# A change to a kernel

A Trainium2 kernel in Tile for eight cores. Each change is traced through the code before it is run; then its result is given, and at the end why.

## The inputs

From the reference program:

~~~python
kernel_name = 'mk_vit_tower_d1_tok_img1024_r4_9f3988'
~~~

The reference program's inputs, by name, type and shape, before any split over the cores:

~~~text
x: bfloat16 [4, 512, 256, 4]
L0_tok_weight: bfloat16 [256, 4]
L0_tok_weighted_sum: bfloat16 [256, 256]
L0_attn_W_qkv: bfloat16 [256, 768]
L0_attn_b_qkv: bfloat16 [768]
L0_attn_W_proj: bfloat16 [256, 256]
L0_attn_b_proj: bfloat16 [256]
L0_ffn_Wr: bfloat16 [256, 8]
L0_ffn_br: bfloat16 [8]
L0_ffn_W1: bfloat16 [8, 256, 1024]
L0_ffn_b1: bfloat16 [8, 1024]
L0_ffn_W2: bfloat16 [8, 1024, 256]
L0_ffn_b2: bfloat16 [8, 256]
~~~

## The kernel

This version passes the check below.

~~~python
import contextlib
import numpy as np
import ml_dtypes
from concourse import mybir
import concourse.bass as bass
from concourse.kernels.custom_comms import mesh
F = mybir.dt.float32
B = mybir.dt.bfloat16
I32 = mybir.dt.int32
AF = mybir.ActivationFunctionType
OP = mybir.AluOpType
AX = mybir.AxisListType
GROUPS = [list(range(8))]
BF = ml_dtypes.bfloat16
def input_shard_spec():
    return {"x": (("core_a", "core_b"), None, None, None)}
def _slopes():
    s = np.array([2.0 ** (-0.5 * (i + 1)) for i in range(16)], np.float32)
    return s.astype(BF).astype(np.float32)
def _constants():
    sl = _slopes()
    iloc = np.arange(256, dtype=np.float32)
    qc = np.zeros((2, 128, 4, 256), np.float32)
    kc = np.zeros((128, 4, 512), np.float32)
    for h in range(16):
        t, r = h // 4, 32 * (h % 4)
        for par in range(2):
            qc[par, r + 16, t, 128:] = sl[h]
            qc[par, r + 17, t, 128:] = -iloc[128:]
            qc[par, r + 18, t, :] = par * sl[h]
            qc[par, r + 19, t, :] = -iloc * par
        kc[r + 16, t, 0:128] = iloc[:128]
        kc[r + 17, t, 0:128] = sl[h]
        kc[r + 18, t, 256:] = iloc - 256
        kc[r + 19, t, 256:] = sl[h]
    p = np.arange(128)
    tri = np.minimum(p[None, :] - p[:, None], 0).astype(np.float32)
    slopes = np.array([2.0 ** (-0.5 * (i + 1)) for i in range(16)])
    decay = np.exp(slopes[None, :, None] * np.minimum(p[:, None, None] - p[None, None, :], 0)).astype(np.float32)
    eye = np.eye(128, dtype=np.float32)
    upper = (p[:, None] < p[None, :]).astype(np.float32)
    iota1 = np.broadcast_to(np.arange(1, 257, dtype=np.float32), (128, 256))
    misc = np.concatenate([eye, tri, upper, iota1], axis=1)
    pmask = np.zeros((8, 128, 8), np.float32)
    for r in range(8):
        pmask[r, :, :r] = 1.0
    onehot = np.zeros((8, 8, 256), np.float32)
    for e in range(8):
        onehot[e, e, :] = 1.0
    return qc, kc, decay, misc, pmask, onehot
def kernel(tc, ins, outs):
    nc = tc.nc
    qc_np, kc_np, se_np, misc_np, pmask_np, oh_np = _constants()
    qc_d = nc.inline_tensor(qc_np.astype(BF), name="c_qc")
    kc_d = nc.inline_tensor(kc_np.astype(BF), name="c_kc")
    se_d = nc.inline_tensor(se_np.astype(BF), name="c_se")
    misc_d = nc.inline_tensor(misc_np.astype(BF), name="c_misc")
    pmask_d = nc.inline_tensor(pmask_np, name="c_pmask")
    oh_d = nc.inline_tensor(oh_np.astype(BF), name="c_oh")
    xin = ins["x"][:, :, :, :].rearrange("b t i d -> (b t) (i d)")
    with (
        tc.tile_pool(name="sb", bufs=1) as sb,
        tc.tile_pool(name="wk", bufs=2) as wk,
        nc.allow_non_contiguous_dma(reason="small bias vectors"),
        contextlib.ExitStack() as phase,
    ):
        pbig = phase.enter_context(tc.tile_pool(name="pbig", bufs=2, space=bass.MemoryType.PSUM))
        psm = phase.enter_context(tc.tile_pool(name="psm", bufs=2, space=bass.MemoryType.PSUM))
        pacc = phase.enter_context(tc.tile_pool(name="pacc", bufs=2, space=bass.MemoryType.PSUM))
        def big(shape, dt=F):
            return pbig.tile(shape, dt, name="big", tag="big")
        def sm(shape, dt=F):
            return psm.tile(shape, dt, name="sm", tag="sm")
        def acc(shape, dt=F):
            return pacc.tile(shape, dt, name="acc", tag="acc")
        ET = mybir.EngineType
        pid = nc.sync.partition_id()
        half = pid % 2
        identt = sb.tile([128, 128], B, name="identt")
        wsb = sb.tile([128, 2, 256], B, name="wsb")
        wsm = sb.tile([128, 2, 4], B, name="wsm")
        xs = [sb.tile([128, 2, 1024], B, name=f"x{hf}") for hf in range(2)]
        wqkv = sb.tile([128, 2, 768], B, name="wqkv")
        qc = sb.tile([128, 4, 256], B, name="qc")
        kc = sb.tile([128, 4, 512], B, name="kc")
        decay = sb.tile([128, 16, 128], B, name="decay")
        misc = sb.tile([128, 640], B, name="misc")
        bv = sb.tile([128, 2], B, name="bv")
        wproj = sb.tile([128, 2, 256], B, name="wproj")
        bproj = sb.tile([1, 256], B, name="bproj")
        br = sb.tile([128, 8], B, name="br")
        wr = sb.tile([128, 2, 8], B, name="wr")
        pmask = sb.tile([128, 8], F, name="pmask")
        b1p = sb.tile([128, 1024], B, name="b1p")
        b2p = sb.tile([128, 256], B, name="b2p")
        ohp = sb.tile([128, 8, 256], B, name="ohp")
        w1 = [sb.tile([128, 2, 1024], B, name=f"w1_{e}") for e in range(8)]
        w2 = [sb.tile([128, 8, 256], B, name=f"w2_{e}") for e in range(8)]
        bqkv = ins["L0_attn_b_qkv"]
        junk = sb.tile([128, 512], B, name="junk")
        brow = sb.tile([1, 2, 16, 32], B, name="brow")
        quarter = sb.tile([1, 2], B, name="quarter")
        nc.vector.memset(junk[:], 0.0)
        nc.vector.memset(brow[:], 0.0)
        nc.vector.memset(quarter[:, 0:1], 0.25)
        nc.vector.memset(quarter[:, 1:2], 1.0)
        wqk = sb.tile([128, 2, 2, 16, 32], B, name="wqk")
        nc.gpsimd.memset(wqk[:], 0.0)
        with tc.manual_schedule(engines={ET.SP}):
            nc.scalar.dma_start(out=identt[:], in_=misc_d[:, 0:128])
            nc.scalar.dma_start(out=wsb[:], in_=ins["L0_tok_weighted_sum"][:, :].rearrange("(b p) i -> p b i", p=128))
            nc.scalar.dma_start(out=wsm[:], in_=ins["L0_tok_weight"][:, :].rearrange("(b p) d -> p b d", p=128))
            for t in range(2):
                nc.sync.dma_start(out=xs[0][:, t, :], in_=xin[bass.ds(half * 256 + t * 128, 128), :])
            nc.sync.dma_start(out=xs[1][:], in_=xin[bass.ds((1 - half) * 256, 256), :].rearrange("(t p) f -> p t f", p=128))
            nc.scalar.dma_start(out=wqkv[:], in_=ins["L0_attn_W_qkv"][:, :].rearrange("(b p) f -> p b f", p=128))
            nc.sync.dma_start(out=qc[:], in_=qc_d[bass.ds(half, 1), :, :, :].rearrange("o p t q -> p (o t) q"))
            nc.scalar.dma_start(out=brow[:, :, :, 0:16], in_=bqkv[0:512].rearrange("(o w h d) -> o w h d", o=1, w=2, d=16))
            nc.sync.dma_start(out=kc[:], in_=kc_d[:, :, :])
            nc.sync.dma_start(out=bv[:], in_=bqkv[512:768].rearrange("(b p) -> p b", p=128))
            nc.sync.dma_start(out=decay[:], in_=se_d[:, :, :])
            nc.sync.dma_start(out=misc[:, 128:640], in_=misc_d[:, 128:640])
            nc.sync.dma_start(out=wproj[:], in_=ins["L0_attn_W_proj"][:, :].rearrange("(b p) f -> p b f", p=128))
            nc.sync.dma_start(out=bproj[:], in_=ins["L0_attn_b_proj"][:].rearrange("(o c) -> o c", o=1))
            nc.sync.dma_start(out=br[:], in_=ins["L0_ffn_br"][:].partition_broadcast(128))
            nc.sync.dma_start(out=wr[:], in_=ins["L0_ffn_Wr"][:, :].rearrange("(b p) e -> p b e", p=128))
            nc.sync.dma_start(out=pmask[:], in_=pmask_d[bass.ds(pid, 1), :, :].rearrange("o p r -> (o p) r"))
            for e in range(8):
                nc.sync.dma_start(out=w1[e][:], in_=ins["L0_ffn_W1"][e, :, :].rearrange("(k p) h -> p k h", p=128))
                nc.sync.dma_start(out=w2[e][:], in_=ins["L0_ffn_W2"][e, :, :].rearrange("(k p) h -> p k h", p=128))
        ident = identt[:]
        upper = misc[:, 256:384]
        iota1 = misc[:, 384:640]
        dg = sb.tile([128, 2, 4, 128], B, name="dg")
        wsmf = sb.tile([128, 2, 4], F, name="wsmf")
        wt_hi = sb.tile([128, 2, 4, 256], B, name="wt_hi")
        wt_lo = sb.tile([128, 2, 4, 256], B, name="wt_lo")
        va = sb.tile([128, 4, 16, 17], B, name="va")
        mhalf = sb.tile([128, 2], F, name="mhalf")
        bqkf = sb.tile([128, 2, 4], F, name="bqkf")
        hnT = sb.tile([128, 2, 512], B, name="hnT")
        hres = sb.tile([128, 2, 256], F, name="hres")
        qa = sb.tile([128, 4, 256], B, name="qa")
        ka = sb.tile([128, 4, 512], B, name="ka")
        wflat = wqk[:].rearrange("p c w h d -> p c w (h d)")
        wbb = sb.tile([128, 2, 128], B, name="wbb")
        oT = [sb.tile([128, 2, 256], B, name=f"oT{i}") for i in range(2)]
        osb = [sb.tile([128, 2, 256], B, name=f"osb{i}") for i in range(2)]
        eye2 = sb.tile([128, 2, 256], B, name="eye2")
        ones = sb.tile([128, 128], B, name="ones")
        avg = sb.tile([128, 128], B, name="avg")
        identf = sb.tile([128, 128], F, name="identf")
        wrc = sb.tile([128, 2, 8], F, name="wrc")
        wrs = sb.tile([128, 2, 2, 8], B, name="wrs")
        wpT = sb.tile([128, 2, 256], B, name="wpT")
        wpr = sb.tile([128, 2, 8], F, name="wpr")
        wprs = sb.tile([128, 2, 2, 8], B, name="wprs")
        hrT = sb.tile([128, 2, 256], F, name="hrT")
        def token_weights(ib, ob, ps):
            nc.tensor.matmul(ps, wsb[:, ob, ib * 128:(ib + 1) * 128], dg[:, ob], start=True, stop=True)
            return wt_hi[:, ib, :, ob * 128:(ob + 1) * 128], wt_lo[:, ib, :, ob * 128:(ob + 1) * 128]
        xT = {}
        def turn_x(hf, t, copy):
            xp = (sm if hf == 0 else acc)([128, 8, 128], B)
            for ib in range(2):
                for d in range(4):
                    src = xs[hf][:, t, :].rearrange("p (b i d) -> p b i d", b=2, d=4)[:, ib, :, d]
                    nc.tensor.transpose(xp[:, ib * 4 + d, :], src, ident)
            xT[hf, t] = sb.tile([128, 8, 128], B, name=f"xT{hf}{t}")
            copy(xT[hf, t][:], xp[:])
        hps, hns = {}, {}
        stat = {}
        def tokens(hf, t, pool):
            hp = pool([128, 256])
            hps[hf, t] = hp
            for c in range(8):
                nc.tensor.matmul(hp[:], xT[hf, t][:, c, :], wt_hi[:, c // 4, c % 4, :], start=(c == 0), stop=(c == 7), skip_group_check=True)
        def moments(hf, t):
            hp = hps[hf, t]
            st = wk.tile([128, 6], F, name="st")
            mv = wk.tile([128, 2], F, name="mv")
            rstd = wk.tile([128, 1], F, name="rstd")
            nc.vector.bn_stats(st[:], hp[:])
            nc.vector.bn_aggr(mv[:], st[:])
            nc.vector.tensor_scalar(rstd[:], mv[:, 1:2], 1e-5, None, op0=OP.add)
            nc.gpsimd.tensor_tensor(rstd[:], rstd[:], mhalf[:, 0:1], op=OP.pow)
            stat[hf, t] = mv, rstd
        def normal(hf, t):
            hp, (mv, rstd) = hps[hf, t], stat[hf, t]
            hn = wk.tile([128, 256], B, name="hn")
            nc.vector.tensor_scalar(hn[:], hp[:], mv[:, 0:1], rstd[:], op0=OP.subtract, op1=OP.mult)
            hns[hf, t] = hn
        def turn_h(hf, t):
            tp = (big if hf == 0 else sm)([128, 2, 128], B)
            for cb in range(2):
                nc.tensor.transpose(tp[:, cb, :], hns[hf, t][:, cb * 128:(cb + 1) * 128], ident)
            c0 = hf * 256 + t * 128
            nc.vector.tensor_copy(hnT[:, :, c0:c0 + 128], tp[:])
        def queries(t, pool=sm):
            ps = pool([128, 256])
            for cb in range(2):
                nc.tensor.matmul(ps[:], wflat[:, cb, 0, t * 128:(t + 1) * 128], hnT[:, cb, 0:256], start=(cb == 0), stop=(cb == 1))
            nc.vector.scalar_tensor_tensor(qa[:, t, :], ps[:], bqkf[:, 0, t:t + 1], qc[:, t, :], op0=OP.add, op1=OP.add)
        def keys(hf, t, pool=sm):
            ps = pool([128, 256])
            cs = slice(hf * 256, hf * 256 + 256)
            for cb in range(2):
                nc.tensor.matmul(ps[:], wflat[:, cb, 1, t * 128:(t + 1) * 128], hnT[:, cb, cs], start=(cb == 0), stop=(cb == 1))
            nc.vector.scalar_tensor_tensor(ka[:, t, cs], ps[:], bqkf[:, 1, t:t + 1], kc[:, t, cs], op0=OP.add, op1=OP.add)
        def values(hf):
            ps = sm([128, 2, 256])
            for t in range(2):
                for cb in range(2):
                    c0 = hf * 256 + t * 128
                    nc.tensor.matmul(ps[:, t, :], hnT[:, cb, c0:c0 + 128], wqkv[:, cb, 512:768], start=(cb == 0), stop=(cb == 1))
            nc.scalar.copy(va[:, hf * 2:hf * 2 + 2, :, 0:16], ps[:].rearrange("p t (h d) -> p t h d", d=16))
        pv = []
        pts = {}
        def router_weights():
            ps = sm([128, 8])
            for cb in range(2):
                nc.tensor.matmul(ps[:], avg[:], wr[:, cb, :], start=(cb == 0), stop=(cb == 1))
            for cb in range(2):
                nc.vector.tensor_tensor(wrc[:, cb, :], wr[:, cb, :], ps[:], op=OP.subtract)
            nc.vector.tensor_copy(wrs[:, :, 0, :], wrc[:])
            nc.vector.tensor_tensor(wrs[:, :, 1, :], wrc[:], wrs[:, :, 0, :], op=OP.subtract)
            tp = sm([128, 2, 256], B)
            for a in range(2):
                for b in range(2):
                    nc.tensor.transpose(tp[:, b, a * 128:(a + 1) * 128], wproj[:, a, b * 128:(b + 1) * 128], ident)
            nc.vector.tensor_copy(wpT[:], tp[:])
        def router_fold():
            ps = sm([128, 2, 8])
            for a in range(2):
                for b in range(2):
                    for i in range(2):
                        nc.tensor.matmul(ps[:, a, :], wpT[:, b, a * 128:(a + 1) * 128], wrs[:, b, i, :], start=(b == 0 and i == 0), stop=(b == 1 and i == 1))
            nc.vector.tensor_copy(wpr[:], ps[:])
            nc.vector.tensor_copy(wprs[:, :, 0, :], wpr[:])
            nc.vector.tensor_tensor(wprs[:, :, 1, :], wpr[:], wprs[:, :, 0, :], op=OP.subtract)
        def residual(t):
            hp = hps[0, t]
            for c in range(8):
                nc.tensor.matmul(hp[:], xT[0, t][:, c, :], wt_lo[:, c // 4, c % 4, :], start=False, stop=False, skip_group_check=True)
            for cb in range(2):
                nc.tensor.matmul(hp[:], bv[:, cb:cb + 1].to_broadcast([128, 128]), wproj[:, cb, :], start=False, stop=False, skip_group_check=True)
            nc.tensor.matmul(hp[:], ones[0:1, :], bproj[:], start=False, stop=True, skip_group_check=True)
            nc.scalar.copy(hres[:, t, :], hp[:])
        def residual_turn():
            for cb in range(2):
                tp = sm([128, 2, 128])
                for q in range(2):
                    nc.tensor.transpose(tp[:, q, :], hres[:, q, cb * 128:(cb + 1) * 128], identf[:])
                nc.vector.tensor_copy(hrT[:, cb, :], tp[:].rearrange("p q t -> p (q t)"))
        def scores(hf, pair):
            t, g = pair // 2, (pair % 2) * 2
            pt = sb.tile([128, 2, 2, 256], B, name=f"pt{hf}{pair}", tag="pt", bufs=6)
            ps = big([128, 2, 2, 256])
            for k in range(2):
                for a in range(2):
                    r = 32 * (g + a)
                    nc.tensor.matmul(ps[:, a, k, :], ka[r:r + 32, t, (hf * 2 + k) * 128:(hf * 2 + k + 1) * 128], qa[r:r + 32, t, :], start=True, stop=True, tile_position=(r, 0))
            nc.scalar.activation(pt[:], ps[:], AF.Exp)
            pts[hf, pair] = pt
        def fade(pair):
                pt = pts[0, pair]
                dgl = pt[:].rearrange("p a k (s q) -> p a (k s) q", q=128)[:, :, 0::3, :]
                nc.gpsimd.tensor_tensor(dgl, dgl, decay[:, pair * 2:pair * 2 + 2, :].unsqueeze(2).to_broadcast([128, 2, 2, 128]), op=OP.mult)
        def weighted(hf, pair):
            pt = pts[hf, pair]
            for a in range(2):
                h = pair * 2 + a
                for q in range(2):
                    for k in range(2):
                        if len(pv) < 2:
                            pv.append(acc([128, 16, 17]))
                        nc.tensor.matmul(pv[q][:, h, :], pt[:, a, k, q * 128:(q + 1) * 128], va[:, hf * 2 + k, h, :], start=(hf == 0 and h == 0 and k == 0), stop=(hf == 1 and k == 1), skip_group_check=True)
        with tc.manual_schedule(engines={ET.PE, ET.DVE, ET.Activation, ET.Pool}):
            wu = big([128, 512])
            for i in range(9):
                nc.tensor.matmul(wu[:], junk[:, 0:128], junk[:], start=True, stop=True)
            nc.gpsimd.memset(mhalf[:], -0.5)
            nc.vector.tensor_copy(wsmf[:], wsm[:])
            for ob in range(2):
                for d in range(4):
                    if ob == 1 and d >= 2:
                        nc.gpsimd.tensor_scalar(dg[:, ob, d, :], ident, wsmf[:, ob, d:d + 1], 0.0, op0=OP.mult, op1=OP.add)
                    else:
                        nc.vector.tensor_scalar(dg[:, ob, d, :], ident, wsmf[:, ob, d:d + 1], None, op0=OP.mult)
            lows = []
            for ob in range(2):
                for ib in range(2):
                    ps = (big, acc)[ob]([128, 512])
                    hi, lo = token_weights(ib, ob, ps[:])
                    if ib == 0:
                        nc.scalar.copy(hi, ps[:])
                    else:
                        nc.vector.tensor_copy(hi, ps[:])
                    lows.append((lo, ps, hi))
            turn_x(0, 0, nc.vector.tensor_copy)
            turn_x(0, 1, nc.scalar.copy)
            for lo, ps, hi in lows[2:]:
                nc.vector.tensor_tensor(lo, ps[:], hi, op=OP.subtract)
            nc.gpsimd.memset(va[:, :, :, 16:17], 1.0)
            for cb in range(2):
                nc.gpsimd.tensor_scalar(wqk[:, cb, 0, :, 0:16], wqkv[:, cb, 0:256].rearrange("p (h d) -> p h d", d=16), 0.25, 0.0, op0=OP.mult, op1=OP.add)
                nc.gpsimd.tensor_copy(wqk[:, cb, 1, :, 0:16], wqkv[:, cb, 256:512].rearrange("p (h d) -> p h d", d=16))
            nc.gpsimd.memset(ones[:], 1.0)
            tokens(0, 0, sm)
            moments(0, 0)
            bp = acc([128, 2, 4])
            for w_ in range(2):
                for t in range(4):
                    nc.tensor.matmul(bp[:, w_, t:t + 1], brow[:, w_, t * 4:(t + 1) * 4, :], quarter[:, w_:w_ + 1], start=True, stop=True)
            nc.scalar.copy(bqkf[:], bp[:])
            tokens(0, 1, sm)
            turn_x(1, 0, nc.scalar.copy)
            turn_x(1, 1, nc.scalar.copy)
            moments(0, 1)
            normal(0, 0)
            nc.vector.tensor_tensor(lows[0][0], lows[0][1][:], lows[0][2], op=OP.subtract)
            normal(0, 1)
            nc.vector.tensor_tensor(lows[1][0], lows[1][1][:], lows[1][2], op=OP.subtract)
            nc.gpsimd.memset(avg[:], 1.0 / 256.0)
            nc.gpsimd.tensor_copy(identf[:], ident)
            nc.gpsimd.memset(wbb[:], 0.0)
            nc.gpsimd.memset(eye2[:], 0.0)
            for i in range(2):
                nc.gpsimd.tensor_copy(eye2[:, i, i * 128:(i + 1) * 128], ident)
                nc.gpsimd.memset(oT[i][:], 0.0)
                nc.gpsimd.memset(osb[i][:], 0.0)
            nc.gpsimd.memset(b1p[:], 0.0)
            nc.gpsimd.memset(b2p[:], 0.0)
            nc.gpsimd.memset(ohp[:], 0.0)
            nc.sync.dma_start(out=b1p[0:8, :], in_=ins["L0_ffn_b1"][:, :])
            nc.sync.dma_start(out=b2p[0:8, :], in_=ins["L0_ffn_b2"][:, :])
            nc.sync.dma_start(out=ohp[0:8, :, :], in_=oh_d[:, :, :])
            turn_h(0, 0)
            tokens(1, 0, acc)
            turn_h(0, 1)
            queries(0, big)
            keys(0, 0, big)
            scores(0, 0)
            moments(1, 0)
            scores(0, 1)
            residual(0)
            residual(1)
            queries(1)
            keys(0, 1)
            tokens(1, 1, acc)
            values(0)
            normal(1, 0)
            moments(1, 1)
            queries(2)
            keys(0, 2)
            scores(0, 2)
            normal(1, 1)
            fade(0)
            turn_h(1, 0)
            scores(0, 3)
            fade(1)
            queries(3)
            keys(0, 3)
            turn_h(1, 1)
            weighted(0, 0)
            scores(0, 4)
            fade(2)
            keys(1, 0)
            weighted(0, 1)
            scores(0, 5)
            fade(3)
            values(1)
            weighted(0, 2)
            scores(0, 6)
            fade(4)
            keys(1, 1)
            weighted(0, 3)
            scores(0, 7)
            fade(5)
            keys(1, 2)
            weighted(0, 4)
            scores(1, 0)
            fade(6)
            keys(1, 3)
            weighted(0, 5)
            scores(1, 1)
            fade(7)
            weighted(0, 6)
            scores(1, 2)
            weighted(1, 0)
            router_weights()
            scores(1, 3)
            weighted(0, 7)
            weighted(1, 1)
            scores(1, 4)
            weighted(1, 2)
            router_fold()
            scores(1, 5)
            weighted(1, 3)
            residual_turn()
            scores(1, 6)
            weighted(1, 4)
            scores(1, 7)
            weighted(1, 5)
            weighted(1, 6)
            weighted(1, 7)
        h2 = sb.tile([128, 2, 256], F, name="h2")
        xnb = sb.tile([128, 2, 256], B, name="xnb")
        st2 = sb.tile([128, 2, 6], F, name="st2")
        mv2 = sb.tile([128, 2, 2], F, name="mv2")
        rstd2 = sb.tile([128, 2], F, name="rstd2")
        lg = sb.tile([128, 2, 8], F, name="lg")
        rs = sb.tile([128, 2, 16], F, name="rs")
        y = sb.tile([128, 2, 256], B, name="y")
        yT = [sb.tile([128, 2, 128], B, name=f"yT{q}") for q in range(2)]
        okm = sb.tile([128, 32], F, name="okm")
        okc = sb.tile([128, 1], F, name="okc")
        okb = sb.tile([128, 1], B, name="okb")
        bad = sb.tile([1, 4], I32, name="bad")
        pp = [None, None]
        def project():
            for q in range(2):
                nc.vector.reciprocal(rs[:, q, :], pv[q][:, :, 16])
                nc.vector.tensor_tensor(y[:, q, :].rearrange("p (h d) -> p h d", d=16), pv[q][:, :, 0:16], rs[:, q, :].unsqueeze(2).to_broadcast([128, 16, 16]), op=OP.mult)
                tp = big([128, 2, 128], B)
                for cb in range(2):
                    nc.tensor.transpose(tp[:, cb, :], y[:, q, cb * 128:(cb + 1) * 128], ident)
                if q == 0:
                    nc.scalar.copy(yT[q][:], tp[:])
                else:
                    nc.vector.tensor_copy(yT[q][:], tp[:])
            for q in range(2):
                for cb in range(2):
                    nc.tensor.matmul(pp[q][:], yT[q][:, cb, :], wproj[:, cb, :], start=(cb == 0), stop=(cb == 1))
        def exact_attention():
            for h in range(16):
                t, r = h // 4, 32 * (h % 4)
                for q in range(2):
                    ps = big([128, 512])
                    nc.tensor.matmul(ps[:], qa[r:r + 32, t, q * 128:(q + 1) * 128], ka[r:r + 32, t, :], start=True, stop=True, tile_position=(r, 0))
                    dia = ps[:, q * 128:(q + 1) * 128]
                    nc.vector.scalar_tensor_tensor(dia, misc[:, 128:256], 2.0 ** (-0.5 * (h + 1)), dia, op0=OP.mult, op1=OP.add)
                    mx = wk.tile([128, 1], F, name="mx")
                    nc.vector.reduce_max(mx[:], ps[:], axis=AX.X)
                    nc.vector.tensor_scalar(mx[:], mx[:], -1.0, None, op0=OP.mult)
                    pe = sb.tile([128, 512], B, name="pe", tag="pt", bufs=6)
                    nc.scalar.activation(pe[:], ps[:], AF.Exp, bias=mx[:])
                    tp = big([128, 4, 128], B)
                    for k in range(4):
                        nc.tensor.transpose(tp[:, k, :], pe[:, k * 128:(k + 1) * 128], ident)
                    pq = sb.tile([128, 4, 128], B, name="pq", tag="pt", bufs=6)
                    nc.vector.tensor_copy(pq[:], tp[:])
                    for k in range(4):
                        nc.tensor.matmul(pv[q][:, h, :], pq[:, k, :], va[:, k, h, :], start=(k == 0), stop=(k == 3))
        ET = mybir.EngineType
        with tc.manual_schedule(engines={ET.PE, ET.DVE, ET.Activation, ET.Pool}):
            lp = sm([128, 3, 8])
            for q in range(2):
                pp[q] = (sm, acc)[0]([128, 256]) if q == 0 else big([128, 256])
            project()
            nc.vector.tensor_scalar(okm[:], rs[:].rearrange("p q h -> p (q h)"), 1e-15, None, op0=OP.is_ge)
            nc.vector.scalar_tensor_tensor(okm[:], rs[:].rearrange("p q h -> p (q h)"), 1e15, okm[:], op0=OP.is_le, op1=OP.mult, accum_out=okc[:])
            nc.vector.tensor_copy(okb[:], okc[:])
            nc.tensor.matmul(lp[:, 2, 0:1], ones[:], okb[:], start=True, stop=True)
            nc.vector.tensor_scalar(bad[:, 0:1], lp[0:1, 2, 0:1], 4095.5, None, op0=OP.is_lt)
        flag = nc.values_load(bad[0:1, 0:1], min_val=0, max_val=1, skip_runtime_bounds_check_because="a comparison gives 0 or 1")
        with tc.If(flag > 0):
            exact_attention()
            project()
        with tc.manual_schedule(engines={ET.PE, ET.DVE, ET.Activation, ET.Pool}):
            for q in range(2):
                for cb in range(2):
                    nc.tensor.matmul(lp[:, q, :], hrT[:, cb, q * 128:(q + 1) * 128], wrc[:, cb, :], start=(cb == 0), stop=False)
                for cb in range(2):
                    for i in range(2):
                        nc.tensor.matmul(lp[:, q, :], yT[q][:, cb, :], wprs[:, cb, i, :], start=False, stop=(cb == 1 and i == 1))
            for q in range(2):
                nc.vector.tensor_tensor(h2[:, q, :], pp[q][:], hres[:, q, :], op=OP.add)
                nc.vector.bn_stats(st2[:, q, :], h2[:, q, :])
            for q in range(2):
                nc.vector.bn_aggr(mv2[:, q, :], st2[:, q, :])
            nc.vector.tensor_scalar(rstd2[:], mv2[:, :, 1], 1e-5, None, op0=OP.add)
            nc.gpsimd.tensor_tensor(rstd2[:], rstd2[:], mhalf[:, 0:2], op=OP.pow)
            for q in range(2):
                nc.vector.scalar_tensor_tensor(lg[:, q, :], lp[:, q, :], rstd2[:, q:q + 1], br[:], op0=OP.mult, op1=OP.add)
        top = sb.tile([128, 2, 8], F, name="top")
        ntop = sb.tile([128, 2], F, name="ntop")
        ex = sb.tile([128, 2, 8], F, name="ex")
        sel = sb.tile([128, 2, 8], B, name="sel")
        wts = sb.tile([128, 2, 8], F, name="wts")
        wsum = sb.tile([128, 2], F, name="wsum")
        for q in range(2):
            nc.vector.max(top[:, q, :], lg[:, q, :])
            nc.vector.tensor_scalar(sel[:, q, :], lg[:, q, :], top[:, q, 1:2], None, op0=OP.is_ge)
        for q in range(2):
            nc.vector.tensor_scalar(xnb[:, q, :], h2[:, q, :], mv2[:, q, 0:1], rstd2[:, q:q + 1], op0=OP.subtract, op1=OP.mult)
        nc.vector.tensor_scalar(ntop[:], top[:, :, 0], -1.0, None, op0=OP.mult)
        for q in range(2):
            nc.scalar.activation(ex[:, q, :], lg[:, q, :], AF.Exp, bias=ntop[:, q:q + 1])
        rk = sm([128, 3, 8])
        nc.tensor.matmul(rk[:, 0, :], upper, sel[:, 0, :], start=True, stop=True)
        nc.tensor.matmul(rk[:, 1, :], ones[:], sel[:, 0, :], start=True, stop=False)
        nc.tensor.matmul(rk[:, 1, :], upper, sel[:, 1, :], start=False, stop=True)
        nc.tensor.matmul(rk[:, 2, :], ones[:], sel[:, 0, :], start=True, stop=False)
        nc.tensor.matmul(rk[:, 2, :], ones[:], sel[:, 1, :], start=False, stop=True)
        rank1 = sb.tile([128, 2, 8], F, name="rank1")
        cnt = sb.tile([128, 8], F, name="cnt")
        cnti = sb.tile([1, 16], I32, name="cnti")
        big2 = sb.tile([1, 8], F, name="big2")
        nc.vector.tensor_scalar(cnti[:, 0:8], rk[0:1, 2, :], 1.0, None, op0=OP.max)
        nc.vector.tensor_scalar(big2[:], rk[0:1, 2, :], 128.0, 255.0, op0=OP.is_gt, op1=OP.mult)
        nc.vector.tensor_scalar(cnti[:, 8:16], big2[:], 1.0, None, op0=OP.add)
        nc.vector.tensor_copy(cnt[:], rk[:, 2, :])
        nc.vector.scalar_tensor_tensor(rank1[:], rk[:, 0:2, :], 1.0, sel[:], op0=OP.add, op1=OP.mult)
        cnt_all = sb.tile([128, 8, 8], F, name="cnt_all")
        mesh.tile_mesh_allgather_device(tc, cnt_all[:], cnt[:], "R p f -> S p R f", replica_groups=GROUPS)
        warm = sb.tile([1, 1], F, name="warm")
        nc.scalar.activation(warm[:], ex[0:1, 1, 0:1], AF.Gelu)
        phase.close()
        for q in range(2):
            nc.vector.scalar_tensor_tensor(wts[:, q, :], ex[:, q, :], 1.0, sel[:, q, :], op0=OP.mult, op1=OP.mult, accum_out=wsum[:, q:q + 1])
        nc.vector.reciprocal(wsum[:], wsum[:])
        nc.vector.tensor_tensor(wts[:], wts[:], wsum[:].unsqueeze(2).to_broadcast([128, 2, 8]), op=OP.mult)
        pm = phase.enter_context(tc.tile_pool(name="pm", bufs=1, space=bass.MemoryType.PSUM, reuse_waits="tile"))
        regs = {}
        for name, eng, et in (("pe", nc.tensor, ET.PE), ("act", nc.scalar, ET.Activation), ("dve", nc.vector, ET.DVE)):
            k = 8 if name == "act" else 16
            _, vals = nc.values_load_multi_w_load_instructions(cnti[0:1, 0:k], engines=[et], min_val=1, max_val=256, skip_runtime_bounds_check_because="counts of 256 tokens, raised to at least 1")
            r = [eng.shape_register(e) for e in range(k)]
            for e in range(0, 8, 4):
                if name == "pe":
                    eng.move_shape(r[e:e + 4], [[(1, vals[i])] for i in range(e, e + 4)])
                else:
                    eng.move_shape(r[e:e + 4], [[(1, vals[i]), (256, 2)] for i in range(e, e + 4)])
                if name != "act":
                    eng.move_shape(r[8 + e:12 + e], [[(1, vals[8 + i])] for i in range(e, e + 4)])
            regs[name] = r
        pn, an, dn = regs["pe"], regs["act"], regs["dve"]
        wb = sb.tile([128, 2, 128], F, name="wb")
        S = sb.tile([128, 8, 2, 256], B, name="S")
        SW = sb.tile([128, 8, 2, 256], B, name="SW")
        ST = sb.tile([128, 8, 3, 128], B, name="ST")
        xgs = [sb.tile([128, 2, 256], B, name=f"xgs{i}") for i in range(2)]
        gT = [sb.tile([128, 8, 256], B, name=f"gT{i}") for i in range(2)]
        def select(e):
            for t in range(2):
                nc.vector.tensor_scalar(S[:, e, t, :], iota1, rank1[:, t, e:e + 1], None, op0=OP.is_equal)
        def weigh(e):
            for t in range(2):
                nc.vector.tensor_scalar(SW[:, e, t, :], S[:, e, t, :], wb[:, t, e:e + 1], None, op0=OP.mult)
        select(0)
        select(1)
        tmp = sb.tile([128, 8, 8], F, name="tmp")
        base = sb.tile([128, 8], F, name="base")
        nc.vector.tensor_tensor(tmp[:], cnt_all[:].rearrange("p r e -> p e r"), pmask[:].unsqueeze(1).to_broadcast([128, 8, 8]), op=OP.mult)
        nc.vector.reduce_sum(base[:], tmp[:], axis=AX.X)
        gr = sb.tile([128, 2, 8], F, name="gr")
        nc.vector.tensor_tensor(gr[:], rank1[:], base[:].unsqueeze(1).to_broadcast([128, 2, 8]), op=OP.add)
        nc.vector.scalar_tensor_tensor(wb[:, :, 0:8], gr[:], 512.0, wts[:], op0=OP.is_le, op1=OP.mult)
        nc.gpsimd.tensor_copy(wbb[:, :, 0:8], wb[:, :, 0:8])
        fin = pm.tile([128, 2, 256], F, name="fin")
        state = {}
        def gather(e):
            xg = pm.tile([128, 2, 256], F, name="xg", tag="xg")
            for cb in range(2):
                for t in range(2):
                    nc.tensor.matmul(xg[:, cb, :].shape_from_register(pn[e]), xnb[:, t, cb * 128:(cb + 1) * 128], S[:, e, t, :].shape_from_register(pn[e]), start=(t == 0), stop=(t == 1))
            nc.vector.tensor_copy(xgs[e % 2][:].shape_from_register(dn[e]), xg[:].shape_from_register(dn[e]))
        def first(e):
            for u in range(4):
                hp = pm.tile([128, 2, 256], F, name="hp", tag="hp", bufs=3)
                for k in range(2):
                    hb = u * 2 + k
                    o = hp[:, k, :].shape_from_register(pn[e])
                    nc.tensor.matmul(o, b1p[:, hb * 128:(hb + 1) * 128], ohp[:, e, :].shape_from_register(pn[e]), start=True, stop=False)
                    for cb in range(2):
                        nc.tensor.matmul(o, w1[e][:, cb, hb * 128:(hb + 1) * 128], xgs[e % 2][:, cb, :].shape_from_register(pn[e]), start=False, stop=(cb == 1))
                nc.scalar.activation(gT[e % 2][:, u * 2:(u + 1) * 2, :].shape_from_register(an[e]), hp[:].shape_from_register(an[e]), AF.Gelu)
        def flip(e):
            sp = pm.tile([128, 3, 128], B, name="sp", tag="sp")
            for i, (t, s) in enumerate(((0, 0), (1, 0), (1, 1))):
                nc.tensor.transpose(sp[:, i, :], SW[:, e, t, s * 128:(s + 1) * 128], ident)
            nc.scalar.copy(ST[:, e], sp[:])
        def second(e):
            op_ = pm.tile([128, 2, 256], F, name="op", tag="op")
            for cb in range(2):
                for hb in range(8):
                    nc.tensor.matmul(op_[:, cb, :].shape_from_register(pn[e]), w2[e][:, hb, cb * 128:(cb + 1) * 128], gT[e % 2][:, hb, :].shape_from_register(pn[e]), start=(hb == 0), stop=(hb == 7))
            nc.vector.tensor_copy(oT[e % 2][:].shape_from_register(dn[e]), op_[:].shape_from_register(dn[e]))
        def turn(e):
            tr = pm.tile([128, 2, 256], F, name="tr", tag="tr")
            o_ = oT[e % 2]
            for cb in range(2):
                nc.tensor.matmul(tr[:, 0, cb * 128:(cb + 1) * 128], o_[:, cb, 0:128], ident, start=True, stop=True)
            for cb in range(2):
                nc.tensor.matmul(tr[:, 1, :].shape_from_register(pn[8 + e]), o_[:, cb, 128:256], eye2[:, cb, :].shape_from_register(pn[8 + e]), start=(cb == 0), stop=(cb == 1))
            nc.vector.tensor_copy(osb[e % 2][:, 0, :], tr[:, 0, :])
            nc.vector.tensor_copy(osb[e % 2][:, 1, :].shape_from_register(dn[8 + e]), tr[:, 1, :].shape_from_register(dn[8 + e]))
        def combine(e):
            os_ = osb[e % 2]
            nc.tensor.matmul(fin[:, 0, :], ST[:, e, 0, :], os_[:, 0, :], start=(e == 0), stop=False, skip_group_check=True)
            nc.tensor.matmul(fin[:, 1, :], ST[:, e, 1, :], os_[:, 0, :], start=False, stop=False, skip_group_check=True)
            nc.tensor.matmul(fin[:, 1, :].shape_from_register(pn[8 + e]), ST[:, e, 2, :], os_[:, 1, :].shape_from_register(pn[8 + e]), start=False, stop=(e == 7), skip_group_check=True)
        wTp = sb.tile([128, 2, 128], B, name="wTp")
        with tc.manual_schedule(engines={ET.PE, ET.DVE}):
            gather(0)
            for i in range(10):
                if i < 8:
                    first(i)
                if i < 6:
                    select(i + 2)
                if 1 <= i < 9:
                    weigh(i - 1)
                if i < 7:
                    gather(i + 1)
                if i >= 2:
                    turn(i - 2)
                if 1 <= i < 9:
                    second(i - 1)
                if 1 <= i < 9:
                    flip(i - 1)
                if i >= 2:
                    combine(i - 2)
                if i == 4:
                    tp = pm.tile([128, 2, 128], B, name="sp", tag="sp")
                    for t in range(2):
                        nc.tensor.transpose(tp[:, t, :], wbb[:, t, :], ident)
                    nc.scalar.copy(wTp[:], tp[:])
                if i == 5:
                    for t in range(2):
                        nc.tensor.matmul(fin[:, t, :], wTp[:, t, :], b2p[:], start=False, stop=False, skip_group_check=True)
        res = sb.tile([128, 2, 256], B, name="res")
        nc.vector.tensor_tensor(res[:], fin[:], h2[:], op=OP.add)
        every = sb.tile([128, 8, 512], B, name="every")
        mesh.tile_mesh_allgather_device(tc, every[:], res[:].rearrange("p t c -> p (t c)"), "R p f -> S p R f", replica_groups=GROUPS)
        nc.sync.dma_start(
            out=outs[0][:, :, :].rearrange("b t c -> (b t) c").rearrange("(r t p) c -> p (r t) c", t=2, p=128),
            in_=every[:].rearrange("p r (t c) -> p (r t) c", t=2),
        )
~~~

## The check

Each version is built for the chip and then run in the instruction-level simulator with its race detector on. The run must end, and the outputs must be finite and agree with the reference within bounds. A version can fail by a data race, a semaphore race, a deadlock, NaN or inf, wrong values, a read of memory that it has not written, or a refusal by the build. The simulator fills memory that was never written with NaN and refuses most reads of bytes that still belong to an earlier tile. Tile gives a tile its slot at its first write; tiles of one tag take their slots in the order in which the code first writes them, while other ready work may be reordered; a deadlock over slots is found when the kernel is built. The race detector takes semaphore waits and drains, with what follows from them, as order. Queue order serves between TensorE's matmuls and transposes, except in the row-tile case below; on another engine it does not order a compute instruction's write after an earlier compute instruction's read, whatever the distance. It also counts as data races, when nothing orders them, two engines on one PSUM bank and 32-partition quadrant, reads included; two matmuls from different row tiles of one tiling mode into one bank and quadrant; and two Pool instructions in which different Q7 cores both read or both write the same 16 partitions, the cores being counted from each operand's start partition. A wait on an engine's compute instruction covers its earlier compute instructions. Most reads of SBUF or PSUM bytes last written under another tensor's name are refused, padding included.

## Change 1, to the kernel above

~~~diff
--- before.py
+++ after.py
@@ -156,6 +156,7 @@
         wpr = sb.tile([128, 2, 8], F, name="wpr")
         wprs = sb.tile([128, 2, 2, 8], B, name="wprs")
         hrT = sb.tile([128, 2, 256], F, name="hrT")
+        lres = sb.tile([128, 2, 8], F, name="lres")
         def token_weights(ib, ob, ps):
             nc.tensor.matmul(ps, wsb[:, ob, ib * 128:(ib + 1) * 128], dg[:, ob], start=True, stop=True)
             return wt_hi[:, ib, :, ob * 128:(ob + 1) * 128], wt_lo[:, ib, :, ob * 128:(ob + 1) * 128]
@@ -252,6 +253,12 @@
                 for q in range(2):
                     nc.tensor.transpose(tp[:, q, :], hres[:, q, cb * 128:(cb + 1) * 128], identf[:])
                 nc.vector.tensor_copy(hrT[:, cb, :], tp[:].rearrange("p q t -> p (q t)"))
+        def residual_logits():
+            ps = sm([128, 2, 8])
+            for q in range(2):
+                for cb in range(2):
+                    nc.tensor.matmul(ps[:, q, :], hrT[:, cb, q * 128:(q + 1) * 128], wrc[:, cb, :], start=(cb == 0), stop=(cb == 1))
+            nc.vector.tensor_copy(lres[:], ps[:])
         def scores(hf, pair):
             t, g = pair // 2, (pair % 2) * 2
             pt = sb.tile([128, 2, 2, 256], B, name=f"pt{hf}{pair}", tag="pt", bufs=6)
@@ -402,6 +409,7 @@
             weighted(1, 4)
             scores(1, 7)
             weighted(1, 5)
+            residual_logits()
             weighted(1, 6)
             weighted(1, 7)
         h2 = sb.tile([128, 2, 256], F, name="h2")
@@ -410,6 +418,7 @@
         mv2 = sb.tile([128, 2, 2], F, name="mv2")
         rstd2 = sb.tile([128, 2], F, name="rstd2")
         lg = sb.tile([128, 2, 8], F, name="lg")
+        lgc = sb.tile([128, 2, 8], F, name="lgc")
         rs = sb.tile([128, 2, 16], F, name="rs")
         y = sb.tile([128, 2, 256], B, name="y")
         yT = [sb.tile([128, 2, 128], B, name=f"yT{q}") for q in range(2)]
@@ -418,10 +427,14 @@
         okb = sb.tile([128, 1], B, name="okb")
         bad = sb.tile([1, 4], I32, name="bad")
         pp = [None, None]
-        def project():
+        def project(check):
             for q in range(2):
                 nc.vector.reciprocal(rs[:, q, :], pv[q][:, :, 16])
                 nc.vector.tensor_tensor(y[:, q, :].rearrange("p (h d) -> p h d", d=16), pv[q][:, :, 0:16], rs[:, q, :].unsqueeze(2).to_broadcast([128, 16, 16]), op=OP.mult)
+            if check:
+                nc.vector.tensor_scalar(okm[:], rs[:].rearrange("p q h -> p (q h)"), 1e-15, None, op0=OP.is_ge)
+                nc.vector.scalar_tensor_tensor(okm[:], rs[:].rearrange("p q h -> p (q h)"), 1e15, okm[:], op0=OP.is_le, op1=OP.mult, accum_out=okc[:])
+            for q in range(2):
                 tp = big([128, 2, 128], B)
                 for cb in range(2):
                     nc.tensor.transpose(tp[:, cb, :], y[:, q, cb * 128:(cb + 1) * 128], ident)
@@ -429,9 +442,27 @@
                     nc.scalar.copy(yT[q][:], tp[:])
                 else:
                     nc.vector.tensor_copy(yT[q][:], tp[:])
+            if check:
+                nc.vector.tensor_copy(okb[:], okc[:])
             for q in range(2):
                 for cb in range(2):
-                    nc.tensor.matmul(pp[q][:], yT[q][:, cb, :], wproj[:, cb, :], start=(cb == 0), stop=(cb == 1))
+                    nc.tensor.matmul(pp[q], yT[q][:, cb, :], wproj[:, cb, :], start=(cb == 0), stop=(cb == 1))
+            if check:
+                nc.tensor.matmul(okp, ones[:], okb[:], start=True, stop=True)
+            for q in range(2):
+                for cb in range(2):
+                    for i in range(2):
+                        nc.tensor.matmul(lp[:, q, :], yT[q][:, cb, :], wprs[:, cb, i, :], start=(cb == 0 and i == 0), stop=(cb == 1 and i == 1))
+            for q in range(2):
+                nc.vector.tensor_tensor(h2[:, q, :], pp[q], hres[:, q, :], op=OP.add)
+                nc.vector.bn_stats(st2[:, q, :], h2[:, q, :])
+                if q == 0 and check:
+                    nc.vector.tensor_scalar(bad[:, 0:1], lp[0:1, 2, 0:1], 4095.5, None, op0=OP.is_lt)
+            for q in range(2):
+                nc.vector.bn_aggr(mv2[:, q, :], st2[:, q, :])
+            nc.vector.tensor_scalar(rstd2[:], mv2[:, :, 1], 1e-5, None, op0=OP.add)
+            nc.vector.tensor_tensor(lgc[:], lp[:, 0:2, :], lres[:], op=OP.add)
+            nc.gpsimd.tensor_tensor(rstd2[:], rstd2[:], mhalf[:, 0:2], op=OP.pow)
         def exact_attention():
             for h in range(16):
                 t, r = h // 4, 32 * (h % 4)
@@ -452,37 +483,19 @@
                     nc.vector.tensor_copy(pq[:], tp[:])
                     for k in range(4):
                         nc.tensor.matmul(pv[q][:, h, :], pq[:, k, :], va[:, k, h, :], start=(k == 0), stop=(k == 3))
-        ET = mybir.EngineType
         with tc.manual_schedule(engines={ET.PE, ET.DVE, ET.Activation, ET.Pool}):
             lp = sm([128, 3, 8])
-            for q in range(2):
-                pp[q] = (sm, acc)[0]([128, 256]) if q == 0 else big([128, 256])
-            project()
-            nc.vector.tensor_scalar(okm[:], rs[:].rearrange("p q h -> p (q h)"), 1e-15, None, op0=OP.is_ge)
-            nc.vector.scalar_tensor_tensor(okm[:], rs[:].rearrange("p q h -> p (q h)"), 1e15, okm[:], op0=OP.is_le, op1=OP.mult, accum_out=okc[:])
-            nc.vector.tensor_copy(okb[:], okc[:])
-            nc.tensor.matmul(lp[:, 2, 0:1], ones[:], okb[:], start=True, stop=True)
-            nc.vector.tensor_scalar(bad[:, 0:1], lp[0:1, 2, 0:1], 4095.5, None, op0=OP.is_lt)
+            ps = sm([128, 2, 256])
+            pp = [ps[:, 0, :], ps[:, 1, :]]
+            okp = lp[:, 2, 0:1]
+            project(True)
         flag = nc.values_load(bad[0:1, 0:1], min_val=0, max_val=1, skip_runtime_bounds_check_because="a comparison gives 0 or 1")
         with tc.If(flag > 0):
             exact_attention()
-            project()
+            project(False)
         with tc.manual_schedule(engines={ET.PE, ET.DVE, ET.Activation, ET.Pool}):
             for q in range(2):
-                for cb in range(2):
-                    nc.tensor.matmul(lp[:, q, :], hrT[:, cb, q * 128:(q + 1) * 128], wrc[:, cb, :], start=(cb == 0), stop=False)
-                for cb in range(2):
-                    for i in range(2):
-                        nc.tensor.matmul(lp[:, q, :], yT[q][:, cb, :], wprs[:, cb, i, :], start=False, stop=(cb == 1 and i == 1))
-            for q in range(2):
-                nc.vector.tensor_tensor(h2[:, q, :], pp[q][:], hres[:, q, :], op=OP.add)
-                nc.vector.bn_stats(st2[:, q, :], h2[:, q, :])
-            for q in range(2):
-                nc.vector.bn_aggr(mv2[:, q, :], st2[:, q, :])
-            nc.vector.tensor_scalar(rstd2[:], mv2[:, :, 1], 1e-5, None, op0=OP.add)
-            nc.gpsimd.tensor_tensor(rstd2[:], rstd2[:], mhalf[:, 0:2], op=OP.pow)
-            for q in range(2):
-                nc.vector.scalar_tensor_tensor(lg[:, q, :], lp[:, q, :], rstd2[:, q:q + 1], br[:], op0=OP.mult, op1=OP.add)
+                nc.vector.scalar_tensor_tensor(lg[:, q, :], lgc[:, q, :], rstd2[:, q:q + 1], br[:], op0=OP.mult, op1=OP.add)
         top = sb.tile([128, 2, 8], F, name="top")
         ntop = sb.tile([128, 2], F, name="ntop")
         ex = sb.tile([128, 2, 8], F, name="ex")
~~~

### Trace

1. Hunks in order.
 - New SBUF tile `lres` [128,2,8] fp32.
 - New `residual_logits()`: an `sm` PSUM tile [128,2,8], four fp32 matmuls, and a DVE copy to `lres`. It is called between `weighted(1, 5)` and `weighted(1, 6)`.
 - New SBUF tile `lgc` [128,2,8] fp32.
 - `project(check)`: both `rs`/`y` halves come first, the `okm`/`okc` check goes in the middle, and the `okp` matmul, `lp` logits, `h2`, statistics, `lgc` and `pow` follow.
 - Second `ET` removed. `pp` becomes two halves of one `sm` tile `ps` [128,2,256]; `okp = lp[:, 2, 0:1]`.
 - The block after the `If` keeps only `lg` from `lgc`, `rstd2` and `br`.

2. Names. `project` reads `pp`, `lp` and `okp` as closure variables. All three are assigned in `kernel` before `project(True)`, and `pp = [ps[:, 0, :], ps[:, 1, :]]` rebinds the same outer variable. `h2`, `st2`, `mv2`, `rstd2` and `lgc` are created above the definition. `ET` is already bound at the top of `kernel`. The reused outer name `ps` changes no closure, since the inner functions assign their own. These close.

3. SBUF space. The large tiles leave little room, so bytes per partition are added with small tiles rounded to 32. From `identt` to `wqk`: 105152. From `dg` to `hrT`: 32736, giving 137888. `xT`: 8192, giving 146080. `pt`, 6 x 2048: 158368. `h2` to `bad`: 5664, giving 164032. `top` to `warm`: 768, giving 164800. `wb` to `gT`: 33280, giving 198080. `tmp`, `base`, `gr`, `wTp`, `res`, `every`: 10080, giving 208160. `wk` twice 640: 209440. The new `lres` and `lgc` add 64 each: 209568. The usable 208 KiB is about 212,800, so about 3,200 remain by this sum. Any staging inside the mesh helper is not printed.

4. PSUM space and slots. `pbig` has tiles up to 4 KiB, twice: 4 banks. `psm` and `pacc` have 2 each, 8 in all. The new `ps` is 2 x 256 x 4 = 2048 bytes, exactly one bank, so `sm` does not grow. First writes in `sm` near the end: `residual_turn` cb 0, cb 1, the `residual_logits` tile, then `pp`'s `ps` (its matmuls precede `okp`), then `lp`, then `rk`. With two slots, the logits tile waits for the first `hrT` copy, `ps` for the second, and `lp` for the `lres` copy. All three are DVE copies issued earlier. `rk` waits for the last reads of `ps`, the `h2` additions, which come ahead of `lg` and `sel`. No cycle appears.

5. Does placing `lp`'s and `ps`'s last accesses inside the `If` strand their slots? `rk` after the `If` needs `ps`'s slot. Its matmuls consume `sel`, made from `lg`, which reads `lgc`, so data order already puts them after both copies of `project`. The block is scheduled as one unit, and Tile tracks the accessors on either side. The printed lines show no wait that only the skipped path could satisfy.

6. Accumulation in `ps`. The order is `pp[0]` cb 0 start, cb 1 stop, then `pp[1]` cb 0 start, cb 1 stop. The second start clears written-bits across the bank, but the first group is complete, and the Trainium skill's PSUM page says only bits are cleared, not data. `pp[0]` keeps its sum. In `lp`: `okp` is a single start/stop, then q=0 has four matmuls with start at (0,0) and stop at (1,1), then q=1 the same. No group is open when another starts. `residual_logits` is alike: q=0 with cb 0,1, then q=1.

7. Bank conflicts. Could DVE read `pp[0]` while PE writes `pp[1]`? Both `pp` groups come before `h2`'s addition in program order, and Tile orders two engines on one bank of one tensor, so the first addition waits for the last `pp` matmul. The read of `lp[0:1, 2, 0:1]` for `bad` sits after all eight logits matmuls and waits for them as well. `lp` and `ps` are separate tiles in separate banks, so PE on `lp` beside DVE on `ps` does not collide. No row tiles enter these banks: contraction is 128 for every new matmul, whereas `scores` uses `big`.

8. Data before the first read. `hrT` is written in full by `residual_turn` (cb 0 and 1, 256 columns each), called after `scores(1, 5)`/`weighted(1, 3)` and before `residual_logits`. `wrc` and `wprs` come from `router_weights` and `router_fold`, both earlier. `lres` is written in all 2 x 8 columns. `lp[:, 0:2, :]` is written on both q. `okb` is copied from `okc` before the `okp` matmul.

9. Engine order inside `project(True)`. DVE: two `reciprocal`/`y` pairs, `okm`, `okc`, `yT[1]` copy, `okb`, then the `h2` work. PE: four transposes, `pp`, `okp`, `lp`. Activation supplies `yT[0]`. DVE's `yT[1]` copy waits on transposes needing only `y` and free `big` slots; `h2` waits on PE, whose last needs (`yT`, `okb`) precede it on DVE. Every wait points backwards.

10. Operands. `h2` takes PSUM plus SBUF, and `lgc` takes PSUM `lp` plus SBUF `lres`: one PSUM tensor input each, as the VectorE rule requires. Pool's `pow` touches only SBUF `rstd2` and `mhalf`, all starting at partition 0, so its Q7 cores stay on their own partitions. fp32 `hrT` with fp32 `wrc` have matching types.

11. The taken `If`. `exact_attention` rewrites `pv`; `project(False)` recomputes `rs`, `y`, `yT`, `pp`, `lp[:, 0:2]`, `h2`, statistics, `lgc` and `rstd2` from scratch. `rstd2` is refilled by DVE from `mv2` before the in-place power, so it is not raised twice. `lres` depends only on the residual and stays valid. The `big` tag is easier: `pp[1]` no longer holds one of its slots.

12. Values. The old sum accumulated residual logits and projected logits in one PSUM group; the new one adds two fp32 results and then does `lgc * rstd2 + br`. The same terms appear, differing only in rounding order.

13. Forecast: no fault is certain on any schedule. The riskiest new access is DVE reading `pp[0]` in a bank PE also fills with `pp[1]`; it closes with the loop placing all `pp` matmuls before `nc.vector.tensor_tensor(h2[:, q, :], pp[q], hres[:, q, :], op=OP.add)`, which Tile orders by bank. What stays open is small: unseen staging against about 3,200 spare bytes, and slot release across the `If`.

Verdict before the run: it passes the check (chance of passing: 86 in 100).

### Result

The version passed the check.

## Why change 1 passed

A near version deadlocked:

~~~text
concourse.bass_interp.DeadlockException: Deadlock detected!
Tile acc_815 (needed by I-835, InstMatmult from kernel.py::451) is waiting for a slot of tag 'acc' (without tag= or offset=, a tile's tag is its name) of pool 'pacc' (bufs=2); all of that tag's slots are held by acc_513, acc_515.
If the tiles on a line above must be live at the same time, raise bufs= for their tag or give some of them another tag.
Core 0, ins I-836, InstMatmult from kernel.py::455 deadlocked waiting for instruction I-835, InstMatmult from kernel.py::451 to start in instruction I-836
[cut]
~~~

From that version to this one:

~~~diff
--- before.py
+++ after.py
@@ -447,7 +447,7 @@
             for q in range(2):
                 for cb in range(2):
-                    nc.tensor.matmul(pp[q][:], yT[q][:, cb, :], wproj[:, cb, :], start=(cb == 0), stop=(cb == 1))
+                    nc.tensor.matmul(pp[q], yT[q][:, cb, :], wproj[:, cb, :], start=(cb == 0), stop=(cb == 1))
             if check:
-                nc.tensor.matmul(okp[:], ones[:], okb[:], start=True, stop=True)
+                nc.tensor.matmul(okp, ones[:], okb[:], start=True, stop=True)
             for q in range(2):
                 for cb in range(2):
@@ -455,12 +455,12 @@
                         nc.tensor.matmul(lp[:, q, :], yT[q][:, cb, :], wprs[:, cb, i, :], start=(cb == 0 and i == 0), stop=(cb == 1 and i == 1))
             for q in range(2):
-                nc.vector.tensor_tensor(h2[:, q, :], pp[q][:], hres[:, q, :], op=OP.add)
+                nc.vector.tensor_tensor(h2[:, q, :], pp[q], hres[:, q, :], op=OP.add)
                 nc.vector.bn_stats(st2[:, q, :], h2[:, q, :])
                 if q == 0 and check:
-                    nc.vector.tensor_scalar(bad[:, 0:1], okp[0:1, :], 4095.5, None, op0=OP.is_lt)
+                    nc.vector.tensor_scalar(bad[:, 0:1], lp[0:1, 2, 0:1], 4095.5, None, op0=OP.is_lt)
             for q in range(2):
                 nc.vector.bn_aggr(mv2[:, q, :], st2[:, q, :])
             nc.vector.tensor_scalar(rstd2[:], mv2[:, :, 1], 1e-5, None, op0=OP.add)
-            nc.vector.tensor_tensor(lgc[:], lp[:], lres[:], op=OP.add)
+            nc.vector.tensor_tensor(lgc[:], lp[:, 0:2, :], lres[:], op=OP.add)
             nc.gpsimd.tensor_tensor(rstd2[:], rstd2[:], mhalf[:, 0:2], op=OP.pow)
         def exact_attention():
@@ -485,8 +485,8 @@
                         nc.tensor.matmul(pv[q][:, h, :], pq[:, k, :], va[:, k, h, :], start=(k == 0), stop=(k == 3))
         with tc.manual_schedule(engines={ET.PE, ET.DVE, ET.Activation, ET.Pool}):
-            lp = sm([128, 2, 8])
-            pp[0] = sm([128, 256])
-            pp[1] = big([128, 256])
-            okp = acc([128, 1])
+            lp = sm([128, 3, 8])
+            ps = sm([128, 2, 256])
+            pp = [ps[:, 0, :], ps[:, 1, :]]
+            okp = lp[:, 2, 0:1]
             project(True)
         flag = nc.values_load(bad[0:1, 0:1], min_val=0, max_val=1, skip_runtime_bounds_check_because="a comparison gives 0 or 1")
~~~

The easiest place to break was where the check's count and the two projection halves get PSUM. Both `acc` slots hold the attention sums `pv[0]` and `pv[1]`. These are read by `project(True)` and again, after `exact_attention()` rewrites them, by `project(False)` inside the `If`. Neither slot is released before that block, so no further `acc` tile can be first written ahead of it.

The passing code asks for none. `okp = lp[:, 2, 0:1]` puts the count in a spare column of `lp`, and `pp = [ps[:, 0, :], ps[:, 1, :]]` puts both halves in one `sm` bank.

The near version had `okp = acc([128, 1])`. Its message says that tile acc_815 waits for a slot of tag 'acc' whose two slots are held by acc_513 and acc_515, which by the code are likely the two `pv` tiles. I-835 is then the `okp` matmul, and I-836 the logits matmul queued behind it on TensorE. The rule, from the message, is that a tile waits for a slot of its tag until a holder is released.

Sharing the banks is sound: the groups inside `ps` and inside `lp` follow one another, and each starts only after the previous one stopped.

On a chip. No chip run of this version is shown, and a pass in the simulator leaves that open.

The trace in hindsight. The forecast was right. Step 4 decided it by counting `sm` first writes and finding only finished readers in the way; it did not mention that both `acc` slots stay held by `pv`, which is why `okp` had to leave that tag.

Step 3's sums hold when recounted with tiles padded to 32 bytes: 97952 from `identt` to `w2`, 7200 more to `wqk`, and 209568 in all once `lres` and `lgc` are added. The build's acceptance settles that space sufficed.

Step 5 rested on unseen scheduling of the `If`; the result settles that doubt and the mesh staging.

To carry over. When a PSUM tile is added or moved to another tag ahead of a conditional block, check which tiles of that tag the block still reads or writes, since they keep their slots until it is done.
